# A change to a kernel

A Trainium2 kernel in raw Bass for eight cores. Each change is traced through the code before it is run; then its result is given, and at the end why.

## The inputs

From the reference program:

~~~python
kernel_name = 'mk_recurrent_d1_jaxref_1024_9e6274'
~~~

The reference program's inputs, by name, type and shape, before any split over the cores:

~~~text
L0_attn_hidden_states: float32 [16, 2048, 1024]
L0_attn_Wq: float32 [1024, 1024]
L0_attn_bq: float32 [1024]
L0_attn_Wk: float32 [1024, 1024]
L0_attn_bk: float32 [1024]
L0_attn_Wv: float32 [1024, 1024]
L0_attn_bv: float32 [1024]
L0_attn_Wo: float32 [1024, 1024]
L0_attn_bo: float32 [1024]
L0_attn_ln_w: float32 [1024]
L0_attn_ln_b: float32 [1024]
L0_ffn_norm_w: float32 [1024]
L0_ffn_w1: float32 [4096, 1024]
L0_ffn_w3: float32 [4096, 1024]
L0_ffn_w2: float32 [1024, 4096]
L0_ffn_gate_w: float32 [8, 1024]
L0_ffn_a1: float32 [8, 16, 1024]
L0_ffn_b1: float32 [8, 4096, 16]
L0_ffn_a3: float32 [8, 16, 1024]
L0_ffn_b3: float32 [8, 4096, 16]
L0_ffn_a2: float32 [8, 16, 4096]
L0_ffn_b2: float32 [8, 1024, 16]
~~~

## The kernel

This version passes the check below. Parts that the changes do not touch are left out, as marked.

~~~python
import numpy as np
import concourse.bass as bass
import concourse.mybir as mybir
from concourse.bass_utils import run_bass_kernel_spmd
F32 = mybir.dt.float32
BF16 = mybir.dt.bfloat16
U8 = mybir.dt.uint8
AF = mybir.ActivationFunctionType
ALU = mybir.AluOpType
AX = mybir.AxisListType
D = 1024
ND = 8
FF = 4096
NF = 32
NPAIR = 8
S = 2048
NB = 2
NT = 16
NQ = 4
NU = NPAIR * NQ
NJ = 2 * NU
KG = 4
WFC = 8 * 128 + 8 * 128 + 3 * 128
# ... lines 24 to 43 stand in the diff
            return [6, 7]
        if i >= 4 and i % 4 < 2:
            return [2 * (i // 4) - 2 + i % 4]
        return []
# ... lines 48 to 50 left out
def rotation_order():
    rot = {}
    def use(*key):
        rot[key] = len(rot)
    for b in range(NB):
        for i in range(NT + 1):
            if b == 0:
                if i < NT:
                    use("T", b, i)
                if i >= 1:
                    use("G", b, i - 1)
                    for j in early_jobs(b, i - 1):
                        use("J", b, j)
                    use("V", b, i - 1)
            elif i < NT:
                for j in early_jobs(b, i):
                    use("J", b, j)
                use("V", b, i)
        for j in early_jobs(b, NT):
            use("J", b, j)
# ... lines 71 to 87 stand in the diff
                if fl == 0:
                    use("R", b, 0)
                use("H", b, fl)
            if fl >= LAG:
                use("O", b, fl - LAG)
            if fl < NQ * NF - NF and fl % NF == NF - 7:
                use("R", b, fl // NF + 1)
            if b + 1 < NB and fl < NQ * NF:
# ... lines 96 to 100 left out
def build_program():
    nc = bass.Bass("TRN2", target_bir_lowering=False)
    rot = rotation_order()
    x_h = nc.dram_tensor("x", [NB, S, D], F32, kind="ExternalInput").ap()
    out_h = nc.dram_tensor("out", [NB, S, D], F32, kind="ExternalOutput").ap()
    def win(name, shape):
        return nc.dram_tensor(name, shape, F32, kind="ExternalInput").ap()
# ... lines 108 to 110 left out
    wo_h = win("wo", [128, ND * D])
    bqk_h = win("bqk", [128, 24])
    rows_h = win("rows", [4, D])
    wf_h = win("wf", [128, NF * WFC])
    w2_h = win("w2", [128, NF * D])
    a1t_h = win("a1t", [128, ND * 128])
    a3t_h = win("a3t", [128, ND * 128])
    b2c_h = win("b2c", [128, ND * 128])
    gw_h = win("gw", [128, ND * 8])
# ... lines 120 to 126 stand in the diff
    w2b = nc.dram_tensor("w2b", [NF // KG, 128, KG * D], BF16, kind="Internal").ap()
    wvb = nc.dram_tensor("wvb", [128, ND * D], BF16, kind="Internal").ap()
    gsp = nc.dram_tensor("gsp", [NB, 32, S], F32, kind="Internal").ap()
    def sb(name, shape, dt):
# ... lines 131 to 138 stand in the diff
    b2c = sb("b2cs", [128, ND * 128], BF16)
    bqk = sb("bqks", [128, 24], F32)
    st6 = sb("st6", [128, 12], F32)
    lg = sb("lg", [128, 128], F32)
    mvb = [sb(f"mv{b}", [128, 2 * NT], F32) for b in range(NB)]
    tvb = [sb(f"tv{b}", [128, 3 * NT], F32) for b in range(NB)]
    rec = sb("rec", [128, NT], F32)
    s2b = [sb(f"s2{b}", [128, NT], F32) for b in range(NB)]
    s3b = [sb(f"s3{b}", [128, NT], F32) for b in range(NB)]
# ... lines 148 to 160 left out
    r4 = region("r4", 40960)
    r5 = region("r5", 30720)
    x2T = r0(0, NT * D, BF16).rearrange("p (i c t) -> p i c t", i=NT, c=ND)
    qb = r1(0, NPAIR * S, BF16)
    kb = r2(0, NPAIR * S, BF16)
    vb = r3(0, NT * D, BF16)
    wv = r2(16384, ND * D, BF16)
    lnwbc, lnbbc, nwbc = (r5(4096 * n, D, F32) for n in range(3))
    xt = [[r1(4096 * (n + 1), D, F32) for n in range(7)], [r5(12288 + 4096 * n, D, F32) for n in range(2)]]
    nx_of = [7, 2]
# ... lines 171 to 182 left out
    att = [r4(2048 * n, 1024, BF16) for n in range(4)]
    wsl = [[r4(8192 + 4096 * n + 2048 * s, D, BF16) for s in range(2)] for n in range(2)]
    avs = r4(16384, 512, F32)
    dens = r4(18432, 512, F32)
    rden = r4(20480, 512, F32)
    raw = [r4(22528 + 2048 * n, 512, F32) for n in range(2)]
    sqb = [r4(26624 + 1024 * n, 512, BF16) for n in range(2)]
    rq = [r4(28672 + 2048 * n, 512, F32) for n in range(2)]
# ... lines 191 to 197 stand in the diff
    nx = [r2(8192 * n, 4 * D, BF16).rearrange("p (i c t) -> p i c t", i=4, c=ND) for n in range(2)]
    nxflat = [r2(8192 * n, 4 * D, BF16).rearrange("p (i k) -> p i k", i=4) for n in range(2)]
    w2s = [r2(16384 + 8192 * n, KG * D, BF16) for n in range(2)]
    wfs = [r3(4864 * n, WFC, BF16) for n in range(4)]
    wexp = [[r4(8192 + 4096 * n + 2048 * j, 512, F32) for j in range(2)] for n in range(2)]
# ... lines 203 to 215 left out
    ps = nc.alloc_psum_tensor("ps", [128, 4096], F32).ap()
    acc = [ps[:, 3072:3584], ps[:, 3584:4096]]
    def pair(r):
        return ps[:, 1024 * (r % 3):1024 * (r % 3) + 1024]
    def sem(name):
        return nc.alloc_semaphore(name)
    pair_free = [sem(f"pair_free{n}") for n in range(3)]
    def freed(e, r):
        e.wait_ge(pair_free[r % 3], 2 * (r // 3) + 2)
    def take(e, r):
        if r >= 3:
            freed(e, r - 3)
    def first_of_two(e, r):
        e.wait_ge(pair_free[r % 3], 2 * (r // 3) + 1)
    c_rows = sem("c_rows")
# ... lines 231 to 237 stand in the diff
    xn_ld = [sem("xn_ld0"), sem("xn_ld1")]
    wv_ld = sem("wv_ld")
    l_v = sem("l_v")
    l_rs = sem("l_rs")
# ... lines 242 to 246 left out
    t_mm = sem("t_mm")
    nx_st = [sem(f"nx_st{b}") for b in range(NB)]
    v_mm = sem("v_mm")
    g_mm = sem("g_mm")
    g_v = sem("g_v")
    g_e = sem("g_e")
    g_st = sem("g_st")
# ... lines 254 to 259 left out
    j_out = sem("j_out")
    s_mm = sem("s_mm")
    av_mm = sem("av_mm")
    a_av = sem("a_av")
    a_den = sem("a_den")
    a_rec = sem("a_rec")
    a_fin = sem("a_fin")
# ... lines 267 to 272 stand in the diff
    d_xn = sem("d_xn")
    d_pre = sem("d_pre")
    sel_ld = sem("sel_ld")
    d_mm = sem("d_mm")
# ... lines 277 to 302 left out
    NX = 2 * NU * NT
# ... lines 304 to 311 left out
    def sp_program(e):
        for b in range(NB):
            if b == 0:
                for i in range(NT):
                    if i >= 7:
                        e.wait_ge(l_nx, i - 6)
                    e.dma_start(out=xt[0][i % 7], in_=x_h[0, 128 * i:128 * (i + 1), :]).then_inc(x_ld[i % 7], 16)
                    if i == 1:
                        for n, dst in enumerate((lnwbc, lnbbc, nwbc)):
                            e.dma_start(out=dst, in_=rows_h[n, :].partition_broadcast(128)).then_inc(c_rows, 16)
                        e.dma_start(out=bqk, in_=bqk_h).then_inc(c_bqk, 16)
                    if i >= 8:
                        freed(e, rot["T", 0, i - 8])
                        e.dma_start(out=nxsp[0, i - 8], in_=nxs).then_inc(nx_st[0], 16)
                for i in range(NT - 8, NT):
                    freed(e, rot["T", 0, i])
                    e.dma_start(out=nxsp[0, i], in_=nxs).then_inc(nx_st[0], 16)
            e.wait_ge(g_v, 13 * (b + 1) + NT * (b + 1))
            for pb in range(4):
                dst = gsp[b].rearrange("c (i q t) -> c i q t", i=NT, q=4)[:, :, pb, :]
                src = gtr[32 * pb:32 * pb + 32, :].rearrange("c (i t) -> c i t", i=NT)
                e.dma_start(out=dst, in_=src).then_inc(g_st, 16)
# ... lines 334 to 336 left out
            def routing_in(tc):
                n = tc % 2
                cols = slice(512 * tc, 512 * tc + 512)
                for j in range(2):
                    e.dma_start(out=mex[n][j],
                                in_=gsp[b, 8 * j:8 * j + 8, cols].unsqueeze(1).to_broadcast([8, 16, 512])
                                ).then_inc(mx_ld[n], 16)
                    e.dma_start(out=wexp[n][j], in_=gsp[b, 16 + j, cols].partition_broadcast(128)
                                ).then_inc(wx_ld[n], 16)
            e.wait_ge(j_mm, NJ * (b + 1))
# ... lines 347 to 368 stand in the diff
                        tile_stored(e, b, i - 1)
                        e.dma_start(out=dx[(i + 2) % 3], in_=x_h[b, 128 * (i + 2):128 * (i + 3), :]
                                    ).then_inc(dx_ld[(i + 2) % 3], 16)
# ... lines 372 to 374 left out
            for i in range(NT):
# ... lines 376 to 383 left out
                e.dma_start(out=xf[i % 3], in_=x_h[b, 128 * i:128 * (i + 1), :]).then_inc(xf_ld[i % 3], 16)
                if i % 4 == 3 and tc < 2:
                    e.wait_ge(rr_s, NQ * b + tc + 1)
                    tokens_in(tc + 2)
                    routing_in(tc + 2)
            for i in range(NT - 2, NT):
                e.wait_ge(z_f, NT * b + i + 1)
                e.dma_start(out=out_h[b, 128 * i:128 * (i + 1), :], in_=xf[i % 3]).then_inc(out_st[i % 3], 16)
        for n in range(3):
# ... lines 393 to 399 stand in the diff
                for n, wh in enumerate((wk_h, wq_h)):
                    e.dma_start(out=wsl[n][p % 2], in_=wh[:, D * p:D * (p + 1)]).then_inc(ws_ld[n][p % 2], 16)
            def square(j):
                n = NJ * b + j
                freed(e, rot["J", b, j])
                if n >= 2:
                    e.wait_ge(j_ss, n - 1)
                e.tensor_tensor(sqb[j % 2], raw[j % 2], raw[j % 2], ALU.mult).then_inc(j_sq, 1)
            def scaled(j):
                p, ch, kind = job(j)
                dst = (kb, qb)[kind]
# ... lines 411 to 414 left out
                e.wait_ge(j_rs, NJ * b + j + 1)
                e.tensor_tensor(dst[:, S * p + 512 * ch:S * p + 512 * (ch + 1)], raw[j % 2], rq[j % 2],
                                ALU.mult).then_inc(j_out, 1)
# ... lines 418 to 423 left out
            if b == 0:
# ... lines 425 to 428 left out
                for i in range(NT):
                    e.wait_ge(l_np, i + 1)
                    e.wait_ge(t_mm, 2 * i)
                    if i == 0:
                        e.wait_ge(c_rows, 48)
                    e.tensor_tensor(nxb, xt[0][i % 7], nwbc, ALU.mult).then_inc(l_nx, 1)
# ... lines 435 to 442 left out
            else:
# ... lines 444 to 452 left out
                e.wait_ge(rr_s, NQ * b)
# ... lines 454 to 456 left out
            for j in range(8, NJ + 1):
                job_out(j)
                if j % 8 == 0 and j // 8 + 1 < NPAIR:
                    e.wait_ge(j_mm, NJ * b + j)
# ... lines 461 to 466 left out
                        g = f - NF
                        e.dma_start(out=w2b[g], in_=w2_h[:, KG * D * g:KG * D * (g + 1)]).then_inc(w_cv, 16)
                if b == 0 and j == 48:
                    e.dma_start(out=wvb, in_=wv_h).then_inc(w_cv, 16)
            e.wait_ge(j_mm, NJ * (b + 1))
            e.dma_start(out=wo, in_=wo_h).then_inc(wo_ld, 16)
            for ch in range(NQ):
                if ch >= 1:
                    e.wait_ge(n_mm, NQ * b + ch)
                for p in range(NPAIR):
                    q = qb[:, S * p + 512 * ch:S * p + 512 * (ch + 1)]
                    e.wait_ge(a_fin, 2 * NU * b + NQ * p + ch + 1)
                    e.tensor_tensor(sq8[p], q, q, ALU.mult).then_inc(n_sq, 1)
            e.wait_ge(w_cv, 16 * 41)
            e.wait_ge(av_mm, NX * (b + 1))
            for fl in range(NFQ):
# ... lines 483 to 491 left out
                if b + 1 < NB:
                    t0 = NT * (b + 1)
                    if fl == 0:
                        e.wait_ge(l_v, 6 * (t0 + NT))
                        for i in range(2):
                            e.dma_start(out=xt[1][i], in_=x_h[b + 1, 128 * i:128 * (i + 1), :]).then_inc(xn_ld[i], 16)
# ... lines 498 to 502 left out
                    if fl % 8 == 1 and fl > 8:
                        i = fl // 8 - 1
                        freed(e, rot["T", b + 1, i])
                        e.dma_start(out=nxsp[b + 1, i], in_=nxs).then_inc(nx_st[b + 1], 16)
            if b + 1 < NB:
                freed(e, rot["T", b + 1, NT - 1])
                e.dma_start(out=nxsp[b + 1, NT - 1], in_=nxs).then_inc(nx_st[b + 1], 16)
    def pe_program(e):
        def transposes(b, i):
# ... lines 512 to 514 left out
            for n, (src, ready) in enumerate(((x2b, l_x2), (nxb, l_nx))):
                e.wait_ge(ready, t + 1)
                dst = pair(r)[:, 512 * n:512 * (n + 1)].bitcast(BF16)
                for c in range(ND):
                    mm = e.transpose(dst[:, 128 * c:128 * (c + 1)], src[:, 128 * c:128 * (c + 1)], identb)
                mm.then_inc(t_mm, 1)
        def logits(b, i):
# ... lines 522 to 524 left out
            for c in range(ND):
                mm = e.matmul(pair(r)[:, 0:8], nxs[:, 128 * c:128 * (c + 1)], gw[:, 8 * c:8 * (c + 1)],
                              start=(c == 0), stop=(c == ND - 1))
            mm.then_inc(g_mm, 1)
        def values(b, i):
            r = rot["V", b, i]
# ... lines 531 to 533 left out
            take(e, r)
            for c in range(ND):
                for h in range(2):
                    mm = e.matmul(pair(r)[:, 512 * h:512 * (h + 1)], x2T[:, i, c, :],
# ... lines 538 to 544 stand in the diff
                p, ch, kind = job(j)
                r = rot["J", b, j]
                for c in range(4 * half, 4 * half + 4):
                    mm = e.matmul(pair(r)[:, 0:512], wsl[kind][p % 2][:, 128 * c:128 * (c + 1)],
                                  x2T[:, 4 * ch:4 * ch + 4, c, :], start=(c == 0), stop=(c == ND - 1))
                if half == 1:
                    mm.then_inc(j_mm, 1)
            def sums(j):
                r = rot["J", b, j + 1]
                e.wait_ge(j_sq, NJ * b + j + 1)
                e.matmul(pair(r)[:, 512:1024], bd, sqb[j % 2], start=True, stop=True).then_inc(j_ss, 1)
            def claim(j):
                p, ch, kind = job(j)
# ... lines 558 to 583 left out
            def sims(t):
                step, u, c = t // (NU * NT), t // NT % NU, t % NT
                p, ch = unit_of(step, u)
# ... lines 587 to 628 stand in the diff
                e.wait_ge(n_sq, NPAIR * (NQ * b + ch + 1))
                e.wait_ge(sel_ld, 16 * (b + 1))
                take(e, r)
                for p in range(NPAIR):
# ... lines 633 to 638 stand in the diff
                if n % 8 == 0:
                    e.wait_ge(a_fin, 2 * NU * b + NU + NPAIR * (n // 8 + 1))
                take(e, rot["D", b, n])
            def out_project(n, half):
                i, h = n // 2, n % 2
                for c in range(4 * half, 4 * half + 4):
                    mm = e.matmul(pair(rot["D", b, n])[:, 0:512], qb[:, S * c + 128 * i:S * c + 128 * (i + 1)],
                                  wo[:, D * c + 512 * h:D * c + 512 * (h + 1)],
                                  start=(c == 0), stop=(c == ND - 1))
                if half == 1:
                    mm.then_inc(d_mm, 1)
# ... lines 650 to 656 stand in the diff
                    if j < NJ:
# ... lines 658 to 663 stand in the diff
                if t + 2 < NX:
                    sims(t + 2)
                if j is not None and j < NJ:
                    project(j, 1)
                if d is not None:
# ... lines 669 to 679 stand in the diff
            def low_rank_in(tc):
                r = rot["R", b, tc]
                e.wait_ge(nx_ld[tc % 2], 16 * (2 * b + tc // 2 + 1))
                take(e, r)
                for br, at in enumerate((a1t, a3t)):
                    for c in range(ND):
                        mm = e.matmul(pair(r)[:, 512 * br:512 * (br + 1)], at[:, 128 * c:128 * (c + 1)],
                                      nx[tc % 2][:, :, c, :], start=(c == 0), stop=(c == ND - 1))
                    mm.then_inc(r_mm, 1)
            for fl in range(NFQ + LAG):
# ... lines 690 to 692 left out
                if fl < NFQ:
# ... lines 694 to 703 left out
                    if f == 0:
                        e.wait_ge(r_sel, 3 * (NQ * b + tc + 1))
# ... lines 706 to 709 left out
                if 1 <= fl <= NFQ:
                    pf = fl - 1
                    e.wait_ge(h_act, 2 * fg)
                    if pf % NF == 0:
                        e.wait_ge(rr_s, NQ * b + pf // NF)
                    for j in range(2):
                        mm = e.matmul(acc[j], wfs[pf % 4][:, 2304:2432], act[j][pf % 2],
                                      start=(pf % NF == 0), stop=(pf % NF == NF - 1))
                    mm.then_inc(rr_mm, 1)
                if fl >= LAG:
# ... lines 720 to 725 left out
                    if last:
                        e.wait_ge(rr_s, NQ * b + g // 8 + 1)
                    take(e, r)
                    for k in range(KG):
                        for h in range(2):
                            mm = e.matmul(pair(r)[:, 512 * h:512 * (h + 1)],
# ... lines 732 to 734 left out
                    if last:
                        for h in range(2):
                            mm = e.matmul(pair(r)[:, 512 * h:512 * (h + 1)], rrs[:, 128 * tt:128 * (tt + 1)],
                                          b2c[:, 512 * h:512 * (h + 1)], start=False, stop=True)
                    mm.then_inc(o_mm, 1)
# ... lines 740 to 753 left out
    def act_program(e):
        def scales(b, i):
            t = NT * b + i
            v = tvb[b][:, 3 * i:3 * i + 3]
            e.wait_ge(l_v, 6 * (t + 1))
# ... lines 759 to 767 left out
        def evict(b, i):
# ... lines 769 to 774 left out
            e.wait_ge(t_mm, 2 * t + 1)
            e.activation(x2T[:, i, :, :], p[:, 0:1024].rearrange("p (c t) -> p c t", c=ND), AF.Copy
                         ).then_inc(pair_free[r % 3], 1)
# ... lines 778 to 782 left out
        def values_out(b, i):
            r = rot["V", b, i]
            e.wait_ge(v_mm, NT * b + i + 1)
            e.activation(vb[:, D * i:D * (i + 1)], pair(r), AF.Copy).then_inc(pair_free[r % 3], 2)
        for b in range(NB):
# ... lines 788 to 823 left out
            for t in range(NX):
                step, u, c = t // (NU * NT), t // NT % NU, t % NT
                r = rot["S", b, t]
                g = NX * b + t
                e.wait_ge(s_mm, g + 1)
                if g >= 4:
                    e.wait_ge(av_mm, g - 3)
                e.activation(att[t % 4], pair(r), AF.Exp).then_inc(pair_free[r % 3], 2)
# ... lines 832 to 838 left out
                if n is not None:
                    m = NQ * b + n
                    rn = rot["N", b, n]
                    e.wait_ge(n_mm, m + 1)
                    if m >= 1:
                        e.wait_ge(n_rs, m)
                    e.activation(lnt, pair(rn)[:, 0:512], AF.Ln).then_inc(pair_free[rn % 3], 2)
                    freed(e, rn)
                    e.activation(nrm[n], lnt, AF.Exp, scale=0.5).then_inc(n_rs, 1)
                if b + 1 < NB and t == NX - 8:
                    v = tvb[b + 1]
                    e.wait_ge(l_v, 6 * NT * (b + 2))
# ... lines 851 to 853 left out
            for fl in range(NFQ + LAG):
                fg = NFQ * b + fl
                if fl < NFQ:
# ... lines 857 to 860 left out
                    e.activation(silu[0], pair(r)[:, 0:512], AF.Silu).then_inc(h_s0, 1)
                wl = fl - LAG
                if 0 <= wl < NFQ and wl // KG % 8 == 0:
# ... lines 864 to 867 left out
                    e.activation(outacc[wl % KG], pair(ro), AF.Copy).then_inc(pair_free[ro % 3], 2)
                if fl < NFQ:
# ... lines 870 to 872 left out
                    e.activation(silu[1], pair(r)[:, 0:512], AF.Silu).then_inc(pair_free[r % 3], 1)
                if wl >= 0 and wl // KG % 8 == 7:
                    freed(e, rot["O", b, wl])
                    e.activation(outacc[wl % KG], outacc[wl % KG], AF.Silu).then_inc(z_s, 1)
                if b + 1 < NB and fl < NFQ:
                    if fl == 1:
                        experts_in(b + 1, 0)
                    if fl % 8 == 7 and fl // 8 + 1 < NT:
                        experts_in(b + 1, fl // 8 + 1)
# ... lines 882 to 891 stand in the diff
                e.wait_ge(x_ld[i % 7], 16 * (i // 7 + 1))
            else:
                e.wait_ge(xs_ld[i % 2], 16 * (i // 2 + 1))
            e.bn_stats(st6[:, 0:6], x[:, 0:512]).then_inc(l_v, 1)
            e.bn_stats(st6[:, 6:12], x[:, 512:1024]).then_inc(l_v, 1)
            e.wait_ge(l_v, 6 * t + 2)
            e.bn_aggr(mv[:, 2 * i:2 * i + 2], st6).then_inc(l_v, 1)
            e.wait_ge(l_v, 6 * t + 3)
            e.tensor_scalar(tv[:, 3 * i:3 * i + 1], var, 1e-5, None, ALU.add)
            e.tensor_scalar(rec[:, i:i + 1], var, 1e-5, None, ALU.add).then_inc(l_v, 1)
            e.wait_ge(l_v, 6 * t + 4)
            e.reciprocal(rec[:, i:i + 1], rec[:, i:i + 1]).then_inc(l_v, 1)
            e.wait_ge(l_v, 6 * t + 5)
            e.tensor_scalar(tv[:, 3 * i + 1:3 * i + 2], var, rec[:, i:i + 1], 1e-5, ALU.mult, ALU.add)
            e.tensor_scalar(tv[:, 3 * i + 2:3 * i + 3], var, rec[:, i:i + 1], 1e-6, ALU.mult, ALU.add
                            ).then_inc(l_v, 1)
        def normalise_a(i):
# ... lines 909 to 913 left out
            e.scalar_tensor_tensor(tmpa, x, mean, lnwbc, op0=ALU.subtract, op1=ALU.mult).then_inc(l_ta, 1)
            e.tensor_tensor(s2b[0][:, i:i + 1], r[:, 0:1], r[:, 1:2], ALU.mult).then_inc(l_sc, 1)
            e.tensor_tensor(s3b[0][:, i:i + 1], r[:, 0:1], r[:, 2:3], ALU.mult).then_inc(l_sc, 1)
            e.tensor_scalar(nmrb[0][:, i:i + 1], mean, r[:, 0:1], -1.0, ALU.mult, ALU.mult).then_inc(l_sc, 1)
            e.wait_ge(l_sc, 4 * i + 2)
            e.tensor_scalar(nm3b[0][:, i:i + 1], mean, s3b[0][:, i:i + 1], -1.0, ALU.mult, ALU.mult).then_inc(l_sc, 1)
        def normalise_b(i):
            e.wait_ge(l_ta, i + 1)
            e.wait_ge(l_sc, 4 * i + 1)
            e.wait_ge(t_mm, max(2 * i - 1, 0))
            e.scalar_tensor_tensor(x2b, tmpa, s2b[0][:, i:i + 1], lnbbc, op0=ALU.mult, op1=ALU.add
                                   ).then_inc(l_x2, 1)
# ... lines 926 to 931 stand in the diff
                                       op1=ALU.mult).then_inc(l_ta, 1)
            if part == 1:
                e.wait_ge(l_ta, t + 1)
                e.wait_ge(t_mm, 2 * t - 1)
                e.scalar_tensor_tensor(x2b, tmpa, s2b[b][:, i:i + 1], lnbbc, op0=ALU.mult, op1=ALU.add
                                       ).then_inc(l_x2, 1)
            if part == 2:
                e.wait_ge(l_np, t + 1)
                e.wait_ge(t_mm, 2 * t)
                e.tensor_tensor(nxb, xt[1][i % 2], nwbc, ALU.mult).then_inc(l_nx, 1)
        def scales_all(b):
# ... lines 943 to 945 left out
            e.tensor_tensor(s2b[b], tv[:, :, 0], tv[:, :, 1], ALU.mult).then_inc(l_sc, 1)
            e.tensor_tensor(s3b[b], tv[:, :, 0], tv[:, :, 2], ALU.mult).then_inc(l_sc, 1)
            e.scalar_tensor_tensor(nmrb[b], mean, -1.0, tv[:, :, 0], op0=ALU.mult, op1=ALU.mult).then_inc(l_sc, 1)
            e.wait_ge(l_sc, 4 * NT + 3)
            e.tensor_tensor(nm3b[b], nmrb[b], tv[:, :, 2], ALU.mult).then_inc(l_sc, 2)
        def logits_out(b, i):
            r = rot["G", b, i]
            e.wait_ge(g_mm, NT * b + i + 1)
            e.tensor_copy(lg[:, 8 * i:8 * i + 8], pair(r)[:, 0:8]).then_inc(pair_free[r % 3], 2)
            freed(e, r)
            e.sem_inc(g_v, 1)
        for b in range(NB):
            gp = gpack.rearrange("p (i c) -> p i c", i=NT)
            k = (13 + NT) * b + NT
            def raw_out(j):
                p, ch, kind = job(j)
                n = NJ * b + j
                r = rot["J", b, j]
                e.wait_ge(j_mm, n + 1)
                if n >= 2:
                    e.wait_ge(j_out, n - 1)
                e.tensor_scalar(raw[j % 2], pair(r)[:, 0:512], bqk[:, 8 * kind + p:8 * kind + p + 1], None,
                                ALU.add).then_inc(pair_free[r % 3], 2 if j == 0 else 1)
            def guarded(j):
                n = NJ * b + j
                r = rot["J", b, j + 1]
                e.wait_ge(j_ss, n + 1)
                if n >= 2:
# ... lines 974 to 979 stand in the diff
                def spread(ap):
                    return ap.unsqueeze(2).to_broadcast([128, NT, 8])
                e.wait_ge(l_nx, NT * (b + 1))
# ... lines 983 to 988 left out
                e.tensor_scalar(gp[:, :, 0:8], by_tile(mk), 2.0, None, ALU.mult).then_inc(g_v, 1)
                e.scalar_tensor_tensor(lgm, mk, -1e30, lg, op0=ALU.mult, op1=ALU.add).then_inc(g_v, 1)
# ... lines 991 to 996 left out
                e.tensor_scalar(gp[:, :, 8:16], by_tile(mk), 2.0, None, ALU.mult).then_inc(g_v, 1)
            def routing_weights():
                e.wait_ge(g_e, b + 1)
                e.tensor_scalar(gw0, ge, 1.0, None, ALU.add).then_inc(g_v, 1)
                e.wait_ge(g_v, k + 10)
                e.reciprocal(gp[:, :, 16], gw0).then_inc(g_v, 1)
                e.wait_ge(g_v, k + 11)
                e.tensor_tensor(gp[:, :, 17], ge, gp[:, :, 16], ALU.mult).then_inc(g_v, 1)
                e.wait_ge(g_v, k + 12)
                e.transpose(gtr, gpack).then_inc(g_v, 1)
            if b == 0:
                stats(0, 0)
                e.wait_ge(c_rows, 48)
# ... lines 1010 to 1024 left out
            else:
                for i in range(NT):
                    for j in early_jobs(b, i):
                        if j >= 1:
                            guarded(j - 1)
                        raw_out(j)
# ... lines 1031 to 1056 stand in the diff
                        e.wait_ge(bo_ld, 16 * (b + 1))
                e.tensor_scalar(o, o, tvb[b][:, 3 * i:3 * i + 1], nmrb[b][:, i:i + 1], ALU.mult, ALU.add
# ... lines 1059 to 1087 stand in the diff
            def select(tc):
                n, tg = tc % 2, NQ * b + tc
                r = rot["R", b, tc]
                e.wait_ge(mx_ld[n], 32 * (2 * b + tc // 2 + 1))
                e.tensor_tensor(mexd, mex[n][1], mex[n][0], ALU.subtract).then_inc(r_md, 1)
                e.wait_ge(r_md, tg + 1)
                for br in range(2):
                    e.wait_ge(r_mm, 2 * tg + br + 1)
                    tr = pair(r)[:, 512 * br:512 * (br + 1)]
                    e.tensor_tensor(trs[n][br], tr, mex[n][0], ALU.mult).then_inc(r_sel, 1)
                    if br == 0:
                        e.tensor_tensor(trd[n][br], tr, mexd, ALU.mult).then_inc(r_sel, 1)
                    else:
                        e.tensor_tensor(trd[n][br], tr, mexd, ALU.mult).then_inc(pair_free[r % 3], 2)
            for fl in range(NFQ + LAG + 1):
# ... lines 1103 to 1108 left out
                if fl < NFQ:
# ... lines 1110 to 1118 left out
                    e.tensor_tensor(h3w[0], pair(r)[:, 512:1024], wexp[n][0], ALU.mult).then_inc(h_w0, 1)
                if f == 0 and 1 <= tc <= NQ:
                    pn = (tc - 1) % 2
                    e.wait_ge(rr_mm, NF * tg)
                    for j in range(2):
                        e.tensor_tensor(rt[j], acc[j], mex[pn][j], ALU.mult).then_inc(rr_t, 1)
# ... lines 1125 to 1127 left out
                    e.tensor_tensor(rrs, rt[0], rt[1], ALU.add).then_inc(rr_s, 1)
                if fl < NFQ:
# ... lines 1130 to 1133 left out
                    e.tensor_tensor(act[0][fl % 2], silu[0], h3w[0], ALU.mult).then_inc(h_act, 1)
                wl = fl - LAG - 1
                if wl >= 0 and wl // KG % 8 == 7:
# ... lines 1137 to 1141 left out
                    e.tensor_tensor(o, o, sf[i % 2], ALU.mult).then_inc(z_m, 1)
                    e.wait_ge(z_m, m + 1)
                    e.wait_ge(xf_ld[i % 3], 16 * (dx_before[i % 3] * b + i // 3 + 1))
                    e.tensor_tensor(xf[i % 3], o, xf[i % 3], ALU.add).then_inc(z_f, 1)
                wl = fl - LAG
                if 0 <= wl < NFQ and wl // KG % 8 != 0:
# ... lines 1148 to 1151 left out
                    e.tensor_tensor(outacc[tt], pair(ro), outacc[tt], ALU.add).then_inc(pair_free[ro % 3], 2)
                if fl < NFQ:
                    e.wait_ge(h_dl, 2 * fg + 2)
                    e.wait_ge(h_act, max(2 * fg, 0))
                    e.tensor_tensor(h3w[1], pair(r)[:, 512:1024], wexp[n][1], ALU.mult).then_inc(pair_free[r % 3], 1)
                    freed(e, r)
                    e.tensor_tensor(act[1][fl % 2], silu[1], h3w[1], ALU.mult).then_inc(h_act, 1)
# ... lines 1159 to 1162 left out
                    e.tensor_tensor(comb[fl // KG % 2][:, 512 * (fl % KG):512 * (fl % KG + 1)], act[0][fl % 2],
                                    act[1][fl % 2], ALU.add).then_inc(h_cmb, 1)
# ... lines 1165 to 1179 left out
def prep_weights(i):
    def f(x):
        return np.ascontiguousarray(x, dtype=np.float32)
# ... lines 1183 to 1207 left out
    w["b2c"] = f(np.asarray(i["L0_ffn_b2"]).transpose(0, 2, 1).reshape(128, D))
    w["gw"] = f(np.asarray(i["L0_ffn_gate_w"]).T.reshape(8, 128, 8).transpose(1, 0, 2).reshape(128, 64))
    bd = np.zeros((128, 128), np.float32)
    bd[0:64, 0:64] = 1.0
    bd[64:128, 64:128] = 1.0
    w["bd"] = bd
    sel = np.zeros((128, NPAIR, 4, 2, NPAIR, 2), np.float32)
    for p in range(NPAIR):
# ... lines 1216 to 1222 stand in the diff
def kernel(**inputs):
    NCORE = 8
    if "nc" not in _CACHE:
        _CACHE["nc"] = build_program()
    nc = _CACHE["nc"]
    w = prep_weights(inputs)
    x = np.ascontiguousarray(np.asarray(inputs["L0_attn_hidden_states"], dtype=np.float32))
# ... lines 1230 to 1236 left out
~~~

## The check

Each version is built for the chip and then run in the instruction-level simulator with its race detector on. The run must end, and the outputs must be finite and agree with the reference within bounds. A version can fail by a data race, a semaphore race, a deadlock, NaN or inf, wrong values, a read of memory that it has not written, or a refusal by the build. The simulator fills memory that was never written with NaN and refuses most reads of bytes that still belong to an earlier tile.

## Change 1, to the kernel above

~~~diff
--- before.py
+++ after.py
@@ -24,20 +24,24 @@
 LAG = 5
 def job_at(t):
     step, u, c = t // (NU * NT), t // NT % NU, t % NT
-    j = 8 + 2 * u + (c == 10)
-    return j if step == 0 and c in (4, 10) and j <= NJ else None
+    j = 8 + 2 * u + (c == 8)
+    return j if step == 0 and c in (0, 8) and j <= NJ else None
 def unit_of(step, u):
     return (u // NQ, u % NQ) if step == 0 else (u % NPAIR, u // NPAIR)
 def norm_at(t):
     step, u, c = t // (NU * NT), t // NT % NU, t % NT
-    if c == 8 and step == 0 and u == NU - 2:
+    if c == 6 and step == 0 and u == NU - 2:
         return 0
-    if c == 8 and step == 1 and u in (2, 4, 6):
+    if c == 6 and step == 1 and u in (2, 4, 6):
         return u // 2
     return None
+def length_at(t):
+    step, u, c = t // (NU * NT), t // NT % NU, t % NT
+    n = NU * step + u - NU + 1
+    return n if c == 10 and 0 <= n < NU else None
 def proj_at(t):
     step, u, c = t // (NU * NT), t // NT % NU, t % NT
-    return u - NPAIR if step == 1 and c == 12 and u >= NPAIR else None
+    return u - NPAIR - 1 if step == 1 and c == 0 and u > NPAIR else None
 def early_jobs(b, i):
     if b == 0:
         if i == NT:
@@ -71,17 +75,19 @@
         use("S", b, 0)
         use("S", b, 1)
         for t in range(0, 2 * NU * NT, 2):
-            j, n, d = job_at(t), norm_at(t), proj_at(t)
+            j, n, d, w = job_at(t), norm_at(t), proj_at(t), length_at(t)
             if j is not None:
                 use("J", b, j)
             if n is not None:
                 use("N", b, n)
+            if w is not None:
+                use("L", b, w)
             if d is not None:
                 use("D", b, d)
             for t2 in (t + 2, t + 3):
                 if t2 < 2 * NU * NT:
                     use("S", b, t2)
-        for d in range(NU - NPAIR, NU):
+        for d in range(NU - NPAIR - 1, NU):
             use("D", b, d)
         for fl in range(NQ * NF + LAG):
             if fl < NQ * NF:
@@ -120,7 +126,7 @@
     bd_h = win("bd", [128, 128])
     id_h = win("ident", [128, 128])
     ss_h = win("selsum", [128, NPAIR * 128])
-    ns_h = win("negsel", [128, 32])
+    sw_h = win("swapsel", [32, 16])
     nxsp = nc.dram_tensor("nxsp", [NB, NT, 128, D], BF16, kind="Internal").ap()
     ssp = nc.dram_tensor("ssp", [NB, NT, 128, D], F32, kind="Internal").ap()
     wfb = nc.dram_tensor("wfb", [NF, 128, WFC], BF16, kind="Internal").ap()
@@ -131,8 +137,7 @@
         return nc.alloc_sbuf_tensor(name, shape, dt).ap()
     identb = sb("identb", [128, 128], BF16)
     bd = sb("bds", [128, 128], BF16)
-    ones64 = sb("ones64", [128, 64], BF16)
-    negsel = sb("negsels", [128, 32], BF16)
+    swapsel = sb("swapsels", [32, 16], BF16)
     gw = sb("gws", [128, ND * 8], BF16)
     a1t = sb("a1ts", [128, ND * 128], BF16)
     a3t = sb("a3ts", [128, ND * 128], BF16)
@@ -191,7 +196,11 @@
     nrm = [r4(32768 + 1024 * n, 512, BF16) for n in range(NQ)]
     lnt = r4(36864, 512, F32)
     selsum = r4(38912, NPAIR * 128, BF16)
-    sq8 = [r5(20480 + 1024 * n, 512, BF16) for n in range(NPAIR)]
+    sq8 = [r4(22528 + 1024 * n, 512, BF16) for n in range(NPAIR)]
+    vp = [r5(18432 + 6144 * n, 3072, BF16).rearrange("p (c m) -> p c m", c=NT) for n in range(2)]
+    kp = [[r5(8192 * n + 4096 * h, S, BF16) for h in range(2)] for n in range(2)]
+    qp = [[r5(16384 + 1024 * h, 512, BF16) for h in range(2)], [r4(30720 + 1024 * h, 512, BF16) for h in range(2)]]
+    xs = [r4(8192 + 4096 * n, D, F32) for n in range(2)]
     wo = r0(0, ND * D, BF16)
     dx = [r0(16384 + 4096 * n, D, F32) for n in range(3)]
     bobc = r0(28672, D, F32)
@@ -231,7 +240,6 @@
     c_bqk = sem("c_bqk")
     c_id = sem("c_id")
     c_pool = sem("c_pool")
-    c_dve = sem("c_dve")
     w_cv = sem("w_cv")
     x_ld = [sem(f"x_ld{n}") for n in range(7)]
     xs_ld = [sem("xs_ld0"), sem("xs_ld1")]
@@ -267,6 +275,9 @@
     n_sq = sem("n_sq")
     n_mm = sem("n_mm")
     n_rs = sem("n_rs")
+    n_len = sem("n_len")
+    v_rdy = sem("v_rdy")
+    p_rdy = sem("p_rdy")
     wo_ld = sem("wo_ld")
     bo_ld = sem("bo_ld")
     dx_ld = [sem(f"dx_ld{n}") for n in range(3)]
@@ -347,22 +358,31 @@
             e.dma_start(out=bobc, in_=rows_h[3, :].partition_broadcast(128)).then_inc(bo_ld, 16)
             for i in range(3):
                 e.dma_start(out=dx[i], in_=x_h[b, 128 * i:128 * (i + 1), :]).then_inc(dx_ld[i], 16)
-            e.wait_ge(g_st, 64 * (b + 1))
-            e.wait_ge(j_out, NJ * (b + 1))
-            routing_in(0)
-            routing_in(1)
             e.wait_ge(nx_st[b], 16 * NT)
-            for u in range(NU + NPAIR):
+            for u in range(NU + NPAIR + 2):
                 if b + 1 < NB and u % 2 == 0 and u < NU:
                     i = u // 2
                     if i >= 2:
                         e.wait_ge(l_v, 6 * (NT * (b + 1) + i - 1))
-                    e.dma_start(out=xt[1][i % 2], in_=x_h[b + 1, 128 * i:128 * (i + 1), :]).then_inc(xs_ld[i % 2], 16)
+                    e.dma_start(out=xs[i % 2], in_=x_h[b + 1, 128 * i:128 * (i + 1), :]).then_inc(xs_ld[i % 2], 16)
                 if u in (26, 28):
-                    e.wait_ge(s_mm, NX * b + NT * (NU + u))
+                    e.wait_ge(p_rdy, NU * b + u)
                     tokens_in((u - 26) // 2)
-                if u >= NPAIR and u % 2 == 1:
-                    i = (u - NPAIR) // 2
+                if u == 30:
+                    e.wait_ge(g_st, 64 * (b + 1))
+                    e.wait_ge(n_mm, NQ * (b + 1))
+                    if b + 1 < NB:
+                        e.wait_ge(l_v, 6 * (NT * (b + 1) + NT - 1))
+                    routing_in(0)
+                if u == NU + 1:
+                    e.wait_ge(s_mm, NX * (b + 1))
+                    if b + 1 < NB:
+                        for n, dst in enumerate((lnwbc, lnbbc, nwbc)):
+                            e.dma_start(out=dst, in_=rows_h[n, :].partition_broadcast(128)).then_inc(c_rows, 16)
+                        e.wait_ge(l_v, 6 * NT * (b + 2))
+                    routing_in(1)
+                if u >= NPAIR + 2 and u % 2 == 0:
+                    i = (u - NPAIR - 2) // 2
                     e.wait_ge(d_res, 2 * (NT * b + i) + 2)
                     e.dma_start(out=ssp[b, i], in_=dx[i % 3]).then_inc(s_st[i % 3], 16)
                     if i >= 1 and i + 2 < NT:
@@ -393,7 +413,7 @@
             e.wait_ge(out_st[n], 16 * dx_before[n] * NB)
     def pool_program(e):
         e.dma_start(out=identb, in_=id_h).then_inc(c_id, 16)
-        for out, src in ((gw, gw_h), (bd, bd_h), (a1t, a1t_h), (a3t, a3t_h), (b2c, b2c_h), (negsel, ns_h)):
+        for out, src in ((gw, gw_h), (bd, bd_h), (a1t, a1t_h), (a3t, a3t_h), (b2c, b2c_h), (swapsel, sw_h)):
             e.dma_start(out=out, in_=src).then_inc(c_pool, 16)
         for b in range(NB):
             def slices_in(p):
@@ -538,7 +558,6 @@
                                   wv[:, D * c + 512 * h:D * c + 512 * (h + 1)],
                                   start=(c == 0), stop=(c == ND - 1))
             mm.then_inc(v_mm, 1)
-        e.wait_ge(c_dve, 1)
         e.wait_ge(c_id, 16)
         for b in range(NB):
             def project(j, half):
@@ -587,42 +606,31 @@
                 r = rot["S", b, t]
                 if step == 0 and c % 4 == 0:
                     e.wait_ge(j_out, NJ * b + 1 + max(8 * p + 2 * ch + 1, 8 * p + 2 * (c // 4)))
-                if step == 1 and c == 0 and p == 0:
-                    e.wait_ge(n_rs, NQ * b + ch + 1)
+                if step == 1 and c == 0:
+                    e.wait_ge(p_rdy, NU * b + u + 1)
                 take(e, r)
                 for h in range(2):
-                    rows = slice(64 * h, 64 * h + 64)
-                    mm = e.matmul(pair(r)[:, 512 * h:512 * (h + 1)], kb[rows, S * p + 128 * c:S * p + 128 * (c + 1)],
-                                  qb[rows, S * p + 512 * ch:S * p + 512 * (ch + 1)],
-                                  start=True, stop=(step == 0))
-                if step == 0:
-                    mm.then_inc(s_mm, 1)
-            def shifts(t):
-                p, ch = unit_of(1, t // NT % NU)
-                for k in range(2):
-                    for h in range(2):
-                        rows = slice(64 * k + 32 * h, 64 * k + 32 * h + 32)
-                        col = 2 * p + h
-                        mm = e.matmul(pair(rot["S", b, t + k])[:, 512 * h:512 * (h + 1)],
-                                      negsel[rows, col:col + 1].to_broadcast([32, 128]), nrm[ch][rows, :],
-                                      start=False, stop=True)
-                    mm.then_inc(s_mm, 1)
+                    if step == 0:
+                        rows = slice(64 * h, 64 * h + 64)
+                        mm = e.matmul(pair(r)[:, 512 * h:512 * (h + 1)],
+                                      kb[rows, S * p + 128 * c:S * p + 128 * (c + 1)],
+                                      qb[rows, S * p + 512 * ch:S * p + 512 * (ch + 1)], start=True, stop=True)
+                    else:
+                        mm = e.matmul(pair(r)[:, 512 * h:512 * (h + 1)], kp[u % 2][h][:, 128 * c:128 * (c + 1)],
+                                      qp[u % 2][h], start=True, stop=True)
+                mm.then_inc(s_mm, 1)
             def values_sum(t):
                 step, u, c = t // (NU * NT), t // NT % NU, t % NT
                 p, ch = unit_of(step, u)
                 g = 2 * NU * b + NU * step + u
                 freed(e, rot["S", b, t])
                 if c == 0:
-                    e.wait_ge(a_den, g)
+                    e.wait_ge(v_rdy, (NPAIR + NU) * b + (p if step == 0 else NPAIR + u) + 1)
+                    e.wait_ge(a_av, g)
+                v = vp[(p, u)[step] % 2]
                 for h in range(2):
-                    e.matmul(acc[1][64 * h:64 * h + 64, :], ones64, att[t % 4][:, 512 * h:512 * (h + 1)],
-                             start=(c == 0), stop=(c == NT - 1))
-                if c == 0:
-                    e.wait_ge(a_av, g)
-                for h in range(2):
-                    mm = e.matmul(acc[0][64 * h:64 * h + 64, :],
-                                  vb[:, D * c + 128 * p + 64 * h:D * c + 128 * p + 64 * h + 64],
-                                  att[t % 4][:, 512 * h:512 * (h + 1)], start=(c == 0), stop=(c == NT - 1))
+                    mm = e.matmul(acc[h], v[:, c, 64 * h:64 * h + 128], att[t % 4][:, 512 * h:512 * (h + 1)],
+                                  start=(c == 0), stop=(c == NT - 1))
                 mm.then_inc(av_mm, 1)
             def norms(ch):
                 r = rot["N", b, ch]
@@ -633,6 +641,13 @@
                     mm = e.matmul(pair(r)[:, 0:512], selsum[:, 128 * p:128 * (p + 1)], sq8[p],
                                   start=(p == 0), stop=(p == NPAIR - 1))
                 mm.then_inc(n_mm, 1)
+            def lengths(u):
+                p, ch = unit_of(1, u)
+                r = rot["L", b, u]
+                e.wait_ge(n_rs, NQ * b + ch + 1)
+                take(e, r)
+                e.matmul(pair(r)[:, 0:512], swapsel[:, 2 * p:2 * p + 2].unsqueeze(2).to_broadcast([32, 2, 64]),
+                         nrm[ch][0:32, :], start=True, stop=True).then_inc(n_len, 1)
             def out_claim(n):
                 if n == 0:
                     e.wait_ge(wo_ld, 16 * (b + 1))
@@ -650,7 +665,7 @@
             sims(0)
             sims(1)
             for t in range(0, NX, 2):
-                j, n, d = job_at(t), norm_at(t), proj_at(t)
+                j, n, d, w = job_at(t), norm_at(t), proj_at(t), length_at(t)
                 if j is not None:
                     claim(j)
                     sums(j - 1)
@@ -658,6 +673,8 @@
                         project(j, 0)
                 if n is not None:
                     norms(n)
+                if w is not None:
+                    lengths(w)
                 if d is not None:
                     out_claim(d)
                     out_project(d, 0)
@@ -669,11 +686,9 @@
                     out_project(d, 1)
                 if t + 3 < NX:
                     sims(t + 3)
-                if NU * NT <= t + 2 < NX:
-                    shifts(t + 2)
                 values_sum(t)
                 values_sum(t + 1)
-            for d in range(NU - NPAIR, NU):
+            for d in range(NU - NPAIR - 1, NU):
                 out_claim(d)
                 out_project(d, 0)
                 out_project(d, 1)
@@ -882,10 +897,9 @@
                     if fl % 8 == 4:
                         evict(b + 1, fl // 8)
     def dve_program(e):
-        e.memset(ones64[:, :], 1.0).then_inc(c_dve, 1)
         def stats(b, i):
             t = NT * b + i
-            x = xt[b][i % nx_of[b]]
+            x = xt[0][i % 7] if b == 0 else xs[i % 2]
             mv, tv = mvb[b], tvb[b]
             var = mv[:, 2 * i + 1:2 * i + 2]
             if b == 0:
@@ -926,6 +940,8 @@
         def next_norm(b, i, part):
             t = NT * b + i
             if part == 0:
+                if i == 0:
+                    e.wait_ge(c_rows, 96)
                 e.wait_ge(xn_ld[i % 2], 16 * (i // 2 + 1))
                 e.wait_ge(l_x2, t)
                 e.scalar_tensor_tensor(tmpa, xt[1][i % 2], mvb[b][:, 2 * i:2 * i + 1], lnwbc, op0=ALU.subtract,
@@ -974,6 +990,20 @@
                     e.wait_ge(j_out, n - 1)
                 e.tensor_scalar(rq[j % 2], pair(r)[:, 512:1024], 1e-24, None, ALU.max
                                 ).then_inc(pair_free[r % 3], 2 if j + 1 == NJ else 1)
+            def values_spread(step, u):
+                p = u if step == 0 else unit_of(1, u)[0]
+                v = vp[u % 2]
+                if step == 0 and u == 0:
+                    e.wait_ge(t_mm, 2 * NT * (b + 1))
+                    e.wait_ge(g_mm, NT * (b + 1))
+                    e.wait_ge(nx_st[b], 16 * NT)
+                    for n in range(2):
+                        e.memset(vp[n][:, :, 64:128], 1.0)
+                    freed(e, rot["V", b, NT - 1])
+                for h in range(2):
+                    mm = e.tensor_copy(v[:, :, 128 * h:128 * h + 64],
+                                       vb.rearrange("q (c m) -> q c m", c=NT)[:, :, 128 * p + 64 * h:128 * p + 64 * h + 64])
+                mm.then_inc(v_rdy, 1)
             def routing():
                 def by_tile(ap):
                     return ap.rearrange("p (i e) -> p i e", i=NT)
@@ -1031,26 +1061,46 @@
             for j in early_jobs(b, NT):
                 guarded(j - 1)
                 raw_out(j)
+            values_spread(0, 0)
             routing()
-            def unit_out(step, u):
+            def sums_out(step, u):
                 p, ch = unit_of(step, u)
                 g = 2 * NU * b + NU * step + u
                 e.wait_ge(av_mm, NT * (g + 1))
                 e.wait_ge(a_fin, g)
-                e.tensor_copy(dens, acc[1]).then_inc(a_den, 1)
+                e.tensor_copy(dens[0:64, :], acc[0][64:128, :])
+                e.tensor_copy(dens[64:128, :], acc[1][0:64, :]).then_inc(a_den, 1)
                 e.wait_ge(a_den, g + 1)
-                e.scalar_tensor_tensor(avs, dens, bqk[:, 16 + p:17 + p], acc[0], op0=ALU.mult, op1=ALU.add
-                                       ).then_inc(a_av, 1)
+                for h in range(2):
+                    rows = slice(64 * h, 64 * h + 64)
+                    mm = e.scalar_tensor_tensor(avs[rows, :], dens[rows, :], bqk[rows, 16 + p:17 + p],
+                                                acc[h][rows, :], op0=ALU.mult, op1=ALU.add)
+                mm.then_inc(a_av, 1)
+            def divided(step, u):
+                p, ch = unit_of(step, u)
+                g = 2 * NU * b + NU * step + u
                 e.reciprocal(rden, dens).then_inc(a_rec, 1)
                 e.wait_ge(a_rec, g + 1)
                 e.wait_ge(a_av, g + 1)
                 e.tensor_tensor(qb[:, S * p + 512 * ch:S * p + 512 * (ch + 1)], avs, rden, ALU.mult
                                 ).then_inc(a_fin, 1)
-            def out_half(n):
+            def step_two_in(u):
+                p, ch = unit_of(1, u)
+                k2, q2, r = kp[u % 2], qp[u % 2], rot["L", b, u]
+                for h in range(2):
+                    rows = slice(64 * h, 64 * h + 64)
+                    e.tensor_copy(k2[h][rows, :], kb[rows, S * p:S * (p + 1)])
+                    e.tensor_copy(q2[h][rows, :], qb[rows, S * p + 512 * ch:S * p + 512 * (ch + 1)])
+                values_spread(1, u)
+                e.wait_ge(n_len, NU * b + u + 1)
+                e.tensor_copy(q2[0][64:128, :], pair(r)[64:128, 0:512])
+                e.tensor_copy(q2[1][0:64, :], pair(r)[0:64, 0:512]).then_inc(pair_free[r % 3], 2)
+                freed(e, r)
+                e.sem_inc(p_rdy, 1)
+            def out_ready(n):
                 i, h = n // 2, n % 2
                 o = dx[i % 3][:, 512 * h:512 * (h + 1)]
                 m = 2 * NT * b + n
-                r = rot["D", b, n]
                 if h == 0:
                     e.wait_ge(dx_ld[i % 3], 16 * (dx_before[i % 3] * b + i // 3 + 1))
                     if n == 0:
@@ -1059,29 +1109,55 @@
                                 ).then_inc(d_xn, 1)
                 e.wait_ge(d_xn, m + 1)
                 e.tensor_tensor(o, o, bobc[:, 512 * h:512 * (h + 1)], ALU.add).then_inc(d_pre, 1)
+            def out_half(n):
+                i, h = n // 2, n % 2
+                o = dx[i % 3][:, 512 * h:512 * (h + 1)]
+                m = 2 * NT * b + n
+                r = rot["D", b, n]
                 e.wait_ge(d_pre, m + 1)
                 e.wait_ge(d_mm, m + 1)
                 e.tensor_tensor(o, pair(r)[:, 0:512], o, ALU.add).then_inc(pair_free[r % 3], 2)
                 freed(e, r)
                 e.sem_inc(d_res, 1)
+            def job_read(j):
+                if j <= NJ:
+                    guarded(j - 1)
+                if j < NJ:
+                    raw_out(j)
             for u in range(NU):
                 if u >= 1:
-                    unit_out(0, u - 1)
-                for j in (8 + 2 * u, 9 + 2 * u):
-                    if j <= NJ:
-                        guarded(j - 1)
-                    if j < NJ:
-                        raw_out(j)
-                    if j == 8:
-                        routing_weights()
-            unit_out(0, NU - 1)
+                    sums_out(0, u - 1)
+                job_read(8 + 2 * u)
+                if u == 0:
+                    routing_weights()
+                if u >= 1:
+                    divided(0, u - 1)
+                job_read(9 + 2 * u)
+                if u % NQ == 1 and u // NQ + 1 < NPAIR:
+                    values_spread(0, u // NQ + 1)
+                if u == NQ + 2:
+                    e.wait_ge(g_st, 64 * (b + 1))
+                    for n in range(2):
+                        e.memset(kp[n][0][64:128, :], -1.0 / 64.0)
+                        e.memset(kp[n][1][0:64, :], -1.0 / 64.0)
+            e.wait_ge(j_out, NJ * (b + 1))
+            step_two_in(0)
             for u in range(NU):
-                if u >= NPAIR:
-                    out_half(u - NPAIR)
-                unit_out(1, u)
+                sums_out(*((0, NU - 1) if u == 0 else (1, u - 1)))
+                if u > NPAIR:
+                    out_half(u - NPAIR - 1)
+                divided(*((0, NU - 1) if u == 0 else (1, u - 1)))
                 if b + 1 < NB and u % 2 == 0:
                     stats(b + 1, u // 2)
-            for n in range(NU - NPAIR, NU):
+                if u >= NPAIR:
+                    out_ready(u - NPAIR)
+                if u + 1 < NU:
+                    step_two_in(u + 1)
+            sums_out(1, NU - 1)
+            divided(1, NU - 1)
+            for n in range(NU - NPAIR - 1, NU):
+                if n >= NU - NPAIR:
+                    out_ready(n)
                 out_half(n)
             if b + 1 < NB:
                 scales_all(b + 1)
@@ -1216,7 +1292,7 @@
         for h in range(2):
             sel[64 * h:64 * h + 64, p, :, :, p, h] = 1.0
     w["selsum"] = sel.reshape(128, NPAIR * 128)
-    w["negsel"] = -np.tile(np.eye(32, dtype=np.float32), (4, 1))
+    w["swapsel"] = np.eye(32, 16, dtype=np.float32)[:, np.arange(16) ^ 1]
     w["ident"] = np.eye(128, dtype=np.float32)
     return w
 _CACHE = {}
~~~

### Trace

Step 1. Inventory, in diff order.
- `job_at` moves to c 0 and 8, `norm_at` to c 6, `proj_at` to c 0 with n = u-9. `length_at` is new at c 10. `rotation_order` gains "L", and its tail now has 9 D entries.
- `negsel` and `ones64` go; `swapsel` [32,16] arrives.
- `sq8` moves to r4 22528. New: `vp` (r5), `kp` (r5), `qp` (r5/r4), `xs` (r4).
- Semaphore `c_dve` goes; `n_len`, `v_rdy`, `p_rdy` come.
- SP: 42 trips, moved routing loads, `rows_h` reloaded.
- PE: step 2 uses `kp`/`qp`; `shifts` goes; `values_sum` makes 128 columns; `lengths` is new.
- DVE: `stats` source, a `c_rows` 96 wait, `values_spread`, `unit_out` split, `step_two_in`, `out_ready`, new loop order.
- Host: `swapsel`.

Step 2. Layout in bytes. `vp` is 18432..24576 and 24576..30720, ending exactly at `region("r5", 30720)`. `kp` covers 0..16384 and `qp[0]` 16384..18432. In r4, `sq8` is 22528..30720, `qp[1]` 30720..32768 (the bytes of `rq[1]`), and `nrm` starts at 32768. `xs` is 8192..16384, shared with `wsl` and `wexp`. Everything fits, but bytes are shared heavily, so each overlap needs an order.

Step 3. Is the algebra of step 1 right? `vp` has m = 3072/16 = 192: head 0 at 0:64, ones at 64:128, head 1 at 128:192. `v[:, c, 64 * h:64 * h + 128]` is [head0, ones] for h=0 and [ones, head1] for h=1. So `acc[0]` rows 64:128 and `acc[1]` rows 0:64 hold denominators. `dens[0:64]` takes `acc[0][64:128]` and `dens[64:128]` takes `acc[1][0:64]`, matching `avs[rows]` with `acc[h][rows]`. Each scalar_tensor_tensor has one PSUM input, and `dens` and `bqk` start on the same partition.

Step 4. Step 2 algebra. The other 64 rows of `kp` hold -1/64, exact in bf16; those of `qp` hold the norm, so the product adds 64·(-1/64)·norm = -norm. `swapsel` column 2p selects row 2p+1, column 2p+1 selects row 2p. Output rows 0:64 are head 1 and 64:128 head 0; `q2[0][64:128, :]` takes the latter, `q2[1][0:64, :]` the former. In `selsum` the column index is 32a+16b+2p+h, so rows 0..15 of `nrm` are heads 0..15. Correct.

Step 5. Could the host array be misread? `np.eye(32, 16)[:, np.arange(16) ^ 1]` may not be C-ordered. Its shape and values are right, but the loader is in lines left out. Small residual risk.

Step 6. `v_rdy`: 8 + 32 = 40 increments per batch, and PE waits `(NPAIR + NU) * b + ... + 1`. Unit 0 waits 1; step 1 p=7 waits 8; step 2 u=0 waits 9; u=31 waits 40. Slot reuse: p'=k+1 is written at u=4k+1 after `sums_out(0, 4k)`, which waited for `av_mm` past the last unit of p'-2. Step 2 u=0 uses slot 0, last read by p=6, unit 27; u=1 uses slot 1 and comes after `sums_out(0, 31)`. `step_two_in(u + 1)` follows `sums_out(1, u - 1)`, the previous owner of that slot, which also orders `kp` and `qp`. No write precedes its last reader.

Step 7. Deadlock at the turn of the steps? PE issues sims of step 2 u=0 before the last two values sums of unit 31, and waits `p_rdy` 1. DVE runs `step_two_in(0)` before `sums_out(0, 31)`, needing n_len 1, issued at unit 31, c=10. That needs n_rs from `norms(0)` at unit 30, c=6, whose squares need a_fin 29, given by `divided(0, 28)` at DVE trip 29. No cycle. Middle: sims of u+1 are issued at c=14 of u and need `step_two_in(u + 1)` in DVE trip u, which needs n_len u+2 from c=10. That closes, and u=8 needs `norms(1)`, issued at u=2.

Step 8. Projections. n=0 at u=9 waits for a_fin NU+8, that is `divided(1, 7)` in trip 8, before `step_two_in(9)`. `out_half(u - 9)` follows `sums_out(1, u - 1)`, so PE's a_av wait at c=0 is met. n=22 comes at u=31; n=23..31 run in the tail on both engines. `out_ready` gives 0..23 in the loop and 24..31 in the tail. Rotation order J, N, L, D, S is PE's order.

Step 9. SP trips. `range(NU + NPAIR + 2)` is 42; even u from 10 to 40 gives i=0..15, all tiles. At u=10, d_res 2 needs `out_half(1)` in DVE trip 10, which precedes `stats` there; the `xs` load of trip 10 precedes that SP wait. `out_ready(u - 8)` needs a dx tile loaded at SP trip u-2. No ring of waits.

Step 10. `tokens_in` overwrites `kb`: nx[0] covers p=0,1, last copied at u=24 and 25, and p_rdy 26 means 0..25 are finished. nx[1] covers p=2,3, and p_rdy 28 covers u=27. The wait moved correctly with the read from PE to DVE.

Step 11. Is `wexp` loaded over live `xs`? Slot 0 last holds i=14; the wait of 6·(NT(b+1)+15) is its stats. Slot 1 holds i=15, covered by 6·NT·(b+2). `xs` over `wsl` follows `e.wait_ge(j_mm, NJ * (b + 1))`. The `mex` address is left out; `n_mm` and `s_mm` end the `sq8` and `qp` reads before the two loads.

Step 12. `sq8` over `raw`, `sqb`, `rq[0]`: pool writes after its own `scaled(63)`, which waited for j_rs, after DVE, PE and ACT use; later chunks wait n_mm. `qp[1]` over `rq[1]` is first written after DVE's `e.wait_ge(j_out, NJ * (b + 1))`.

Step 13. `kp` over the norm rows. The memset at u=6 follows `routing()`, which waits for `l_nx`, so the pool's reads of `nwbc` are over; the `g_st` wait covers `gtr` wherever it lies. SP reloads the rows after s_mm NX(b+1), and `next_norm` waits for `c_rows` 96 (48+48) at i=0. The first 48 were awaited long before the second group. Pool's xt[1] loads, over `kp[1][1]`, `qp[0]` and `vp[0]`, follow `e.wait_ge(av_mm, NX * (b + 1))`. Both batches redo the memsets of `kp` and of the ones.

Step 14. First writes of `vp` wait for t_mm, g_mm and nx_st, which end PE and DMA use of `nxb`, `x2b`, `nxs`; the copies also wait for the last V release, which shows `vb` written. Where `gpack` and `gtr` lie is left out.

Step 15. Legality. PSUM copies from partition 64 to 0 and back are on VectorE; the hang on the Trainium skill's vector page needs two SBUF inputs in different quadrants, absent here. In `step_two_in`, `p_rdy` follows `freed(e, r)`, the completion of the last copy. `acc` is rewritten only after a_av, which follows the den copies.

Step 16. No fault is met in the printed lines. The riskiest access is PE's read of `kp`/`qp`, closed by `e.wait_ge(p_rdy, NU * b + u + 1)`. What remains is unseen placement in r5 and the host array order. The forecast is a pass.

Verdict before the run: it passes the check (chance of passing: 77 in 100).

### Result

The version was refused by the build.

~~~text
AssertionError: matmul: the stationary operand (lhsT) lowers to [[16, 32], [1, 2], [0, 64]], which must be a [K, M] pattern with exactly one free dimension (got 3 dims including the partition dim); slice or rearrange lhsT so its free dims merge (the compiler back end: "RHS AP can only have one free dimension")
  line 1302, in kernel: _CACHE["nc"] = build_program()
  line 1252, in build_program: block.tensor(pe_program)
  line 677, in pe_program: lengths(w)
  line 649, in lengths: e.matmul(pair(r)[:, 0:512], swapsel[:, 2 * p:2 * p + 2].unsqueeze(2).to_broadcast([32, 2, 64]),
~~~

## Trying a fix

The build refuses the stationary operand in `lengths`. `swapsel[:, 2 * p:2 * p + 2].unsqueeze(2).to_broadcast([32, 2, 64])` lowers to partitions [16, 32] and two free dims, [1, 2] and [0, 64]. Steps 1 and 0 cannot merge, while lhsT may have only one free dim. The change's new matmul line set this off; the removed `shifts` broadcast one column to 128. A repair must supply both heads' norms from patterns with one free dim. An expanded `swapsel` would cost SBUF space. Two matmuls, one column each broadcast to [32, 128], can fill the two halves of the pair that "L" already owns: column 2p gives head 1, column 2p+1 head 0. The copy for `q2[0]` must then read the second half. The lhsT slices of `vp` and `kp` have one free dim.

~~~diff
--- before.py
+++ after.py
@@ -647,6 +647,9 @@
                 e.wait_ge(n_rs, NQ * b + ch + 1)
                 take(e, r)
-                e.matmul(pair(r)[:, 0:512], swapsel[:, 2 * p:2 * p + 2].unsqueeze(2).to_broadcast([32, 2, 64]),
-                         nrm[ch][0:32, :], start=True, stop=True).then_inc(n_len, 1)
+                for n in range(2):
+                    mm = e.matmul(pair(r)[:, 512 * n:512 * (n + 1)],
+                                  swapsel[:, 2 * p + n:2 * p + n + 1].to_broadcast([32, 128]),
+                                  nrm[ch][0:32, :], start=True, stop=True)
+                mm.then_inc(n_len, 1)
             def out_claim(n):
                 if n == 0:
@@ -1094,5 +1097,5 @@
                 values_spread(1, u)
                 e.wait_ge(n_len, NU * b + u + 1)
-                e.tensor_copy(q2[0][64:128, :], pair(r)[64:128, 0:512])
+                e.tensor_copy(q2[0][64:128, :], pair(r)[64:128, 512:1024])
                 e.tensor_copy(q2[1][0:64, :], pair(r)[0:64, 0:512]).then_inc(pair_free[r % 3], 2)
                 freed(e, r)
~~~

Each stationary operand is now [32, 128] with one free dim of step 0, the form `shifts` used. Each matmul fills its own bank of a pair that `take` has reserved, and `n_len` still rises once, on the later matmul. Both copies precede the release by 2, so no count changes. The two halves could be confused, but column 2p+1 selects row 2p, head 0, as `q2[0]` needs. The larger risk is a fault hidden behind the refusal, likely in the shared bytes of r5. Chance of passing: 77 in 100.

The patched version failed with a data race.

~~~text
RaceCondition: Single-core race (core 0)
WRITE(r4) without proper synchronization with prior op READ(r4) which is Pool instruction #214, but this WRITE is only synchronized with Pool instructions through #213.
Prior Instruction I-939 :  PL TensorTensor out=[dt.bfloat16@r2_set+15872:[[16384, 128], [1, 512]]] in=[dt.float32@r4_set+5632:[[10240, 128], [1, 512]], dt.float32@r4_set+7168:[[10240, 128], [1, 512]]] op=AluOpType.mult  update:S[j_out]++1
Current Instruction I-945 :  PL TensorTensor out=[dt.bfloat16@r4_set+11264:[[20480, 128], [1, 512]]] in=[dt.bfloat16@r1_set:[[16384, 128], [1, 512]], dt.bfloat16@r1_set:[[16384, 128], [1, 512]]] op=AluOpType.mult  update:S[n_sq]++1
~~~

### A second try, on top of the first

The build now accepts `lengths`; the first fault is gone and another one that it hid shows. The prior Pool instruction is `scaled(62)`: it reads `raw[0]` (float32 offset 5632, byte 22528) and `rq[0]` (7168, byte 28672) and raises `j_out`. The current one writes `sq8[0]` at bfloat16 offset 11264, again byte 22528. The change's `sq8` line moved it there from r5. Pool waited for `j_rs` before `scaled`, which orders the inputs' writers, but nothing orders the ends of its own last reads before the `n_sq` writes; queue order is not enough for Pool. `scaled(63)` reads `raw[1]`, under `sq8[2]` and `sq8[3]`, with the same slip. A repair can supply Pool's wait for all `j_out` counts of the batch ahead of the squares. Later chunks already wait for `n_mm`.

~~~diff
--- before.py
+++ after.py
@@ -491,4 +491,5 @@
             e.wait_ge(j_mm, NJ * (b + 1))
             e.dma_start(out=wo, in_=wo_h).then_inc(wo_ld, 16)
+            e.wait_ge(j_out, NJ * (b + 1))
             for ch in range(NQ):
                 if ch >= 1:
~~~

The new wait covers every `scaled` read of the batch, so both `raw` buffers and `rq[0]` are free when `sq8` is written. Job 63 is guarded at DVE trip 28, before a_fin reaches the 29 that the first last-pair square needs, and step 0's last unit already waits for the same 64 counts. A deadlock is therefore unlikely. The remaining risk is another overlap in r4 or r5, likely against left-out placements such as `mex` or `gpack`. Chance of passing: 72 in 100.

The patched version passed the check.

The passing run confirms both edits together for the check; the patched version was not run on a chip. The wait cures the reported race by placing a counted end of Pool's last reads before the first squares. "Nothing orders" is too wide: `sq8[7]` of chunk 0 waits for a_fin 29, which already implies 63 counts of `j_out`. The `lengths` form gives up the single matmul for two.

## Why change 1 failed

The deciding rule for the operand comes from the build's message: after the partition, lhsT must merge into one free dimension. The removed `shifts` kept it by broadcasting `negsel[rows, col:col+1]`, one column, to 128.

The second rule is that Pool's own program order does not count, for the check, as the end of an earlier Pool read. The Trainium skill's GPSIMD page says that consecutive Pool instructions are no barrier between the Q7 cores. Its hazard is between different cores. Here both multiplies start at partition 0 and cover all 128 partitions, so each core meets only its own 16. The run therefore shows that the detector asks for this order, and it does not show wrong data from two cores. A wait on `j_rs` shows that the inputs of `scaled` are ready; `j_out`, raised when the multiply completes, shows that they have been read. The square for pair 0 and chunk 0 waits only for one a_fin count of the batch, from a unit that ran long before the last jobs, so it brings no such order. Before the change `sq8` lay in r5 at 20480, clear of `raw` and `rq` in r4, so no wait was needed there.

On a chip. The build refuses this version, so no program exists and nothing reaches a chip.

The trace in hindsight. Step 15, the legality step, went wrong by omission. It examined the VectorE copies between partitions and the wait before `p_rdy`, and never wrote out the operands of the new matmul in `lengths`. Step 4 rightly checked that operand's values and did not deal with its shape. Set beside the deleted `negsel[rows, col:col+1].to_broadcast([32, 128])`, it would have stood out.

Step 12 went wrong too. It took the pool's wait on `j_rs` in `scaled(63)` as enough, but `scaled` itself reads `raw` and `rq` on the pool, and its completion is counted by `j_out`. The run after the first patch reported that race for `scaled(62)`, and the patched version, with `e.wait_ge(j_out, NJ * (b + 1))` ahead of the squares, passed. The same step cites this very wait on DVE for `qp[1]` over `rq[1]`; asking for it on Pool as well would have found the gap.

Step 16 inherits both: it met no fault in the printed lines and put the remaining risk in r5 and the host array, while the refused operand and the r4 overlap stood in the diff.

To carry over. When a change gives a matmul a new stationary operand, write out its step and count per dimension and check that everything after the partition merges into one free dimension. When it moves a buffer over another, find the wait that counts the end of the last read, also when reader and writer are both Pool.
